# A change to a kernel

A Trainium2 kernel in raw Bass. Each change is traced through the code before it is run; then its result is given, and at the end why.

## The inputs

The reference program's inputs, by name, type and shape:

~~~text
L0_attn_x: float32 [2, 2048, 256]
L0_attn_Wq: float32 [256, 256]
L0_attn_Wk: float32 [256, 256]
L0_attn_Wv: float32 [256, 256]
L0_attn_Wo: float32 [256, 256]
L0_attn_Wqp: float32 [256, 256]
L0_attn_Wkp: float32 [256, 256]
L0_attn_lambda_raw: float32 [16]
L0_ffn_W1: float32 [8, 256, 512]
L0_ffn_b1: float32 [8, 512]
L0_ffn_W3: float32 [8, 256, 512]
L0_ffn_b3: float32 [8, 512]
L0_ffn_W2: float32 [8, 512, 256]
L0_ffn_b2: float32 [8, 256]
L0_ffn_Wg: float32 [256, 8]
L0_ffn_bg: float32 [8]
L0_ffn_Wf: float32 [256, 256]
L0_ffn_bf: float32 [256]
~~~

## The kernel

This version passes the check below. Parts that the changes do not touch are left out, as marked.

~~~python
from collections import namedtuple
from contextlib import ExitStack
import math
import numpy as np
import concourse.bass as bass
from concourse import mybir
F32 = mybir.dt.float32
F32R = mybir.dt.float32r
BF16 = mybir.dt.bfloat16
I32 = mybir.dt.int32
U32 = mybir.dt.uint32
ACT = mybir.ActivationFunctionType
ALU = mybir.AluOpType
AX = mybir.AxisListType
P = 128
B, S, D, H = 2, 2048, 256, 16
HD = D // H
T = B * S
DK = D // P
KINDS = 3
FEAT = KINDS * HD
DUO = 2
GROUPS = H // DUO
HALF = P // DUO
CH = 512
NCH = T // CH
TPC = CH // P
QUAD = 4
NQ = H // QUAD
QC = S // CH
VW = 32
NE, HID, TOPK = 8, 512, 2
NT = T // P
HK = HID // P
SLOT_TILES = T * TOPK // P + NE - 1
ROW, TOKEN, FIRST_EXPERT = D + 2, D, D + 1
NO_TOKEN = 1e6
REGION_TILES = NT + 1
# ... lines 39 to 45 left out
class Region:
    def __init__(self, first, size):
        self.next, self.last = first, first + size
    def place(self, size):
        at, self.next = self.next, self.next + -(-size // 32) * 32
        assert self.next <= self.last
        return at
BASE = 16512
KB = 1024
EVEN, ODD_SIZE = BASE, 40 * KB + 256
PROBS_AT = EVEN + 40 * KB
W1_AT = PROBS_AT + 48 * KB
W3_AT = W1_AT + 32 * KB
ODD = W3_AT + 32 * KB
ATT_SMALL = ODD + ODD_SIZE
# ... lines 61 to 68 stand in the diff
    def sem(self, name):
        return self.stack.enter_context(self.nc.semaphore(f"{self.stage}_{name}"))
    def sb(self, region, name, shape, dt=F32):
        size = math.prod(shape[1:]) * (2 if dt == BF16 else 4)
        return self.nc.alloc_sbuf_tensor_at(f"{self.stage}_{name}", shape, dt, offset=region.place(size))
    def ps(self, name, shape, dt=F32):
        return self.stack.enter_context(self.nc.psum_tensor(f"{self.stage}_{name}", shape, dt))
# ... lines 76 to 79 left out
def pipelined(eng, count, stages, body=2, unrolled=False):
# ... lines 81 to 97 left out
def since(i, first):
    return not isinstance(i, int) or i >= first
# ... lines 100 to 120 left out
PROBS = 6
# ... lines 122 to 130 stand in the diff
    return max(c for c in range(QC) if FIRST[c] <= s)
# ... lines 132 to 140 left out
UNITS = [(s, *unit) for s in range(STEPS) for unit in units_of(s)]
# ... lines 142 to 152 left out
class Maxima:
# ... lines 154 to 157 left out
        self.maxima = n_.sb(small, "maxima", [P, 2, QUAD * TPC, QC])
        self.neg_max = n_.sb(small, "neg_max", [P, 2, QUAD * TPC])
        self.max_row = n_.sb(small, "max_row", [QUAD * TPC, 2, P])
        self.ring = [n_.ps(f"ps_m{i}", [P, CH]) for i in range(2)]
        self.s_made = n_.sem("future_begun")
        self.s_const = n_.sem("future_ready")
        self.s_mt = n_.sem("max_tile_ready")
        self.s_mr = n_.sem("max_tile_read")
        self.s_neg = n_.sem("neg_max_ready")
        self.s_turn = n_.sem("max_turned")
        self.s_row = n_.sem("max_row_ready")
        self.s_placed = [n_.sem(f"max_row_placed{c}") for c in range(QC)]
        groups = [group for n in range(CHUNKS) for group in max_groups(n)]
        self.early = [(*group, e) for group in groups[:EARLY_GROUPS] for e in range(DUO)]
# ... lines 172 to 182 left out
        half = slice(HALF * e, HALF * e + FEAT)
        pe.matmul(bank[:, 0:width], self.queries[g % 2][half, c, r, P * q:P * q + P],
                  self.keys[g % 2][half, k, r, 0:width], start=True, stop=True).then_inc(self.s_mt, 1)
    def take(self, dve, bank, tile, n, r, q, k, e):
        c = n % QC
        dve.wait_ge(self.s_mt, tile + 1)
        width = CH if k < c else P * (q + 1)
        to = self.maxima[:, n % 2, (DUO * e + r) * TPC + q, k:k + 1]
        if k < c:
            dve.tensor_reduce(to, bank[:, 0:width], AX.X, ALU.max).then_inc(self.s_mr, 1)
        else:
            dve.tensor_tensor_reduce(out=bank[:, 0:width], in0=bank[:, 0:width], in1=self.future[:, CH - width:CH], scale=1.0,
                                     scalar=-NO_LIMIT, op0=ALU.add, op1=ALU.max, accum_out=to).then_inc(self.s_mr, 1)
        if tile + 1 == sum(MAX_TILES[m % QC] for m in range(n + 1)):
            dve.wait_ge(self.s_mr, tile + 1)
            if n >= 2:
                dve.wait_ge(self.s_turn, n - 1)
            dve.tensor_reduce(self.neg_max[:, n % 2], self.maxima[:, n % 2, :, 0:c + 1], AX.X, ALU.max,
                              negate=True).then_inc(self.s_neg, 1)
    def turn(self, pe, bank, n, ident):
        pe.wait_ge(self.s_neg, n + 1)
        pe.transpose(bank[0:QUAD * TPC, 0:P], self.neg_max[:, n % 2], ident[:, :]).then_inc(self.s_turn, 1)
# ... lines 205 to 231 left out
    def take_early(self, dve):
        if self.taken == 0:
            dve.wait_ge(self.s_const, 1)
# ... lines 235 to 241 stand in the diff
        ident = n.sb(small, "ident", [P, P])
# ... lines 243 to 249 stand in the diff
        qk = n.sb(late, "qk", [P, 2, 4, CH])
# ... lines 251 to 263 left out
        ps_a = [n.ps(f"ps_a{k}", [P, CH]) for k in range(2)]
        ps_h = n.ps("ps_h", [P, 2, CH])
        ps_q = n.ps("ps_q", [P, 2, CH])
        s_w = n.sem("weights_loaded")
        s_const = n.sem("constants")
# ... lines 269 to 288 left out
        s_absp = n.sem("abs_phase")
# ... lines 290 to 301 stand in the diff
        rows_in = x.rearrange("b (c t p) d -> (b c) p t d", p=P, t=TPC)
        rows_v = v_rows.rearrange("(c t p) w -> c p t w", p=P, t=TPC)
        @block.sync
        def _(sp):
# ... lines 306 to 312 stand in the diff
                             lambda_raw[duo * DUO:(duo + 1) * DUO].rearrange("(o h) -> o h", o=1).to_broadcast([HD, DUO])).then_inc(s_w, 16)
            def load(i, p):
                if since(i, 2):
                    sp.wait_ge(s_xp, 2 * (i - 1))
# ... lines 317 to 323 stand in the diff
                    sp.wait_ge(s_vout, 16 * (i + 1))
                    for kind in range(KINDS):
                        sp.wait_ge(s_out[kind][p], STORED * (i // 2 + 1))
# ... lines 327 to 344 left out
            for kind in range(KINDS):
                for p in range(2):
                    sp.wait_ge(s_out[kind][p], STORED * NCH // 2)
        @block.tensor
# ... lines 349 to 359 stand in the diff
            def project(i, weight, out, p, ready):
                for c in range(2):
                    for k in range(DK):
                        mm = pe.matmul(out[:, c], weights[:, weight, k, c * P:(c + 1) * P], x_t[:, p, k],
# ... lines 364 to 378 left out
            def project_phase(i, p, side):
                if side == Q and since(i, 2):
                    pe.wait_ge(s_ln, 2 * (i - 1))
# ... lines 382 to 394 stand in the diff
                    pe.wait_ge(s_sq, i + 1)
                    if isinstance(i, int) and i == 0:
# ... lines 397 to 404 left out
                for c in range(2):
                    mm = pe.matmul((ps_q, ps_h)[side][:, c], heads_mean[:, :], amp_sq[:, 2 * side + c], start=True, stop=True)
                mm.then_inc(s_norm, 1)
            def send_more(count):
                for _ in range(count):
                    maxima.send_early(pe)
# ... lines 411 to 419 stand in the diff
                (lambda i, p: sum_norm(i, p, K), 2),
# ... lines 421 to 472 left out
        def _(dve):
# ... lines 474 to 476 left out
            dve.wait_ge(s_const, CONSTS)
            dve.tensor_reduce(same_head[:, :].rearrange("p (q h) -> p q h", h=DUO),
                              ident[:, :].rearrange("p (q d h) -> p q h d", d=HD, h=DUO), AX.X, ALU.add).then_inc(s_heads, 1)
            dve.wait_ge(s_heads, 1)
# ... lines 481 to 486 stand in the diff
            dve.wait_ge(s_ones, 2)
            dve.wait_ge(s_lam, 1)
            dve.tensor_scalar(lam_scale[:, :], lam_tanh[:, :], LAMBDA_MAX, None, ALU.mult).then_inc(s_lam, 1)
            dve.wait_ge(s_lam, 2)
            def keep_x(i, p):
# ... lines 492 to 507 stand in the diff
# ... lines 508 to 554 left out
            pipelined(dve, NCH, [
# ... lines 556 to 565 left out
# ... lines 566 to 571 stand in the diff
                (lambda i, p: key_features(i, p, 0), 3),
                (take_early, 1),
# ... lines 574 to 580 stand in the diff
                (turn_early, 1)])
        @block.gpsimd
        def _(pool):
# ... lines 584 to 589 stand in the diff
                      s_amp=s_amp, s_norm=s_norm, s_ln=s_ln)
class Plan:
    def __init__(self):
        self.events = []
        self.free = dict(pe=0, dve=DVE_TAIL, act=TAIL, pool=0)
        self.mode = None
        self.groups = [group for n in range(CHUNKS) for group in max_groups(n)]
        self.unit = self.value = self.group = 0
        self.slots, self.turns, self.settling, self.keeping = [], [], [], []
# ... lines 599 to 602 left out
        self.arrived, self.routed, self.at_step, self.due, self.started = {}, 0, 0, 0, -SPREAD
        self.puts = []
    def run(self, engine, ns, ready):
        self.free[engine] = max(self.free[engine], ready) + ns
        return self.free[engine]
    def matmul(self, mode, ns, ready):
        if mode != self.mode:
            self.free["pe"] += SWITCH
        self.mode = mode
        return self.run("pe", ns, ready) + SEEN
    def unit_at(self, i):
        g, u = divmod(i, len(UNITS))
        s, r, first, last = UNITS[u]
# ... lines 616 to 635 left out
        step = g * STEPS + s
# ... lines 637 to 677 left out
    def turn(self):
        ready = self.matmul("all", 300, self.turn_ready())
        n = self.turns.pop(0)
        self.slots.append(self.run("dve", 280, ready) + SEEN // 2)
        self.placed_at[n] = self.run("pool", 500, self.slots[-1]) + PLACED
        self.events.append(("turn_max", n))
# ... lines 684 to 688 left out
    def keep_inverse(self):
        n = self.keeping.pop(0)[1]
# ... lines 691 to 697 stand in the diff
        if self.at_step:
            return self.due
# ... lines 700 to 718 stand in the diff
        else:
# ... lines 720 to 729 stand in the diff
        return max(self.puts[0][0], self.free["pool"] + PUT_GAP) if self.puts else None
    def put(self):
        due, i, t, r = self.puts.pop(0)
        self.run("pool", PUT, due)
        self.events.append(("put", i, t, r))
    def made(self):
        left = 0
        while self.value < QUADS * STEPS or self.turns or self.group < len(self.groups) or self.routed < NCH or self.puts:
# ... lines 738 to 744 left out
            put, route = self.put_ready(), self.route_ready()
# ... lines 746 to 752 stand in the diff
            ripe = sum(self.probs_ready(step) <= now + 300 for step in range(self.value, self.steps_scored()))
            if left and values is not None and values <= now + 300:
# ... lines 755 to 775 left out
def ring_slots(plan):
    counts = dict.fromkeys(RING_KINDS, 0)
    counts["max"], counts["turn_max"] = DUO * EARLY_GROUPS, EARLY_ROWS
    taken, slots = [("max", counts["max"] - 1), ("max", counts["max"]), (None, 0)], []
    for kind, *_ in plan:
        if kind in counts:
            slots.append((len(taken) % SLOTS_PS, *taken[-SLOTS_PS]))
            counts[kind] += 1
            taken.append((kind, counts[kind]))
    return slots
# ... lines 786 to 798 left out
    def load(self, sp, g, c):
        row, arrived = g // NQ * QC + c, self.loaded[g % 2][c]
        for tile, rows in ((self.queries, self.rows_q), (self.keys, self.rows_k)):
            for e in range(DUO):
                sp.dma_start(tile[g % 2][HALF * e:HALF * e + FEAT, c].rearrange("f r t -> f (r t)").bitcast(F32),
                             rows[row, DUO * (g % NQ) + e]).then_inc(arrived, 16)
        sp.dma_start(self.values[g % 2][:, TPC * c:TPC * c + TPC],
                     self.rows_v[row, :, :, g % NQ * QUAD * VW:(g % NQ + 1) * QUAD * VW]).then_inc(arrived, 16)
def attend(nc, block, small, features, quads, highest, made, out_parts, inv_rows, first_weights, biases, later, routing):
    plan = Plan().made()
    with ExitStack() as stack:
        n_ = Names(nc, stack, "att")
        out_region = Region(OUT_AT - 128, 4 * KB + 128)
        ident, queries, keys, values, s_qkv = features.ident, quads.queries, quads.keys, quads.values, quads.loaded
        probs = n_.sb(Region(PROBS_AT, 48 * KB), "probs", [P, PROBS, QUAD, CH])
        s_mr, s_row, s_m = highest.s_mr, highest.s_row, highest.s_placed
# ... lines 815 to 818 left out
        ps_m = highest.ring + [n_.ps("ps_m2", [P, CH])]
# ... lines 820 to 829 left out
        s_store = [n_.sem(f"out_stored{i}") for i in range(2)]
        s_expert = n_.sem("first_weights_loaded")
        s_bias = n_.sem("expert_biases_loaded")
# ... lines 833 to 840 stand in the diff
                row = HALF * e + FEAT
                eng.dma_start(keys[i][row:row + 1].rearrange("p c r t -> p (c r t)").bitcast(F32),
                              ones[0:QC * DUO * CH // (P // 2)]).then_inc(s_one[i], 16)
# ... lines 844 to 848 left out
        def _(sp):
# ... lines 850 to 867 left out
            for to, rows in biases:
                sp.dma_start(to, rows).then_inc(s_bias, 16)
            routing.keep_rows(sp, QC - 1)
            for i in range(QC + 1, NCH - 1):
# ... lines 872 to 893 stand in the diff
                k = s - FIRST[c]
                r, first, last = units_of(s)[u]
                if (g, s, u) == (0, 0, 0):
                    pe.wait_ge(features.s_ln, 2 * NCH)
# ... lines 898 to 928 left out
            for event, *what in plan:
# ... lines 930 to 933 left out
                elif event == "max":
                    highest.send(pe, take(), *what)
# ... lines 936 to 957 stand in the diff
# ... lines 958 to 961 left out
# ... lines 962 to 976 stand in the diff
        def _(dve):
            slots = ring_slots(plan)
# ... lines 979 to 992 left out
            for event, *what in plan:
# ... lines 994 to 1003 left out
                elif event == "divide":
                    if what == [0]:
                        dve.wait_ge(s_expert, 16 * len(first_weights))
                    routing.divide(dve, *what)
                elif event == "project":
# ... lines 1009 to 1016 stand in the diff
                    routing.give_places(dve, bank, *what)
# ... lines 1018 to 1064 left out
        self.rstd = n.sb(region, "rstd", [P, TPC])
# ... lines 1066 to 1070 left out
        self.s_done = n.sem("rows_normed")
# ... lines 1072 to 1102 left out
def multiply_rows(pe, out, turned, weight):
    for t in range(TPC):
        for k in range(DK):
            mm = pe.matmul(out[:, t], turned[:, k, t * P:(t + 1) * P], weight[:, k],
                           start=(k == 0), stop=(k == DK - 1))
    return mm
def weight_blocks(to, weight):
    return [(to[:, k], weight[:, k * P:(k + 1) * P].rearrange("e p h -> p e h")) for k in range(to.shape[1])]
class RouteConstants:
# ... lines 1112 to 1114 left out
        self.before = n.sb(small, "before", [P, P], BF16)
# ... lines 1116 to 1124 left out
        self.s_const = n.sem("constants")
    def make(self, pool):
# ... lines 1127 to 1133 left out
        pool.affine_select(out=self.before[:, :], in_=self.before[:, :], compare_op=ALU.is_gt, fill=0.0, base=0,
                           pattern=[[1, P]], channel_multiplier=-1).then_inc(self.s_const, 1)
        pool.iota(self.number[:, :], [[1, NE]], base=1, channel_multiplier=0, **inexact).then_inc(self.s_const, 1)
        pool.iota(self.tile_no[:, :], [[1, SLOT_TILES]], base=0, channel_multiplier=0, **inexact).then_inc(self.s_const, 1)
        for tile in (self.starts, self.reached):
# ... lines 1139 to 1145 stand in the diff
        self.out_parts, self.inv_rows, self.sorted_rows = out_parts, inv_rows, sorted_rows
        self.rows_in = x.rearrange("b (c t p) d -> (b c) p t d", p=P, t=TPC)
        self.rows_kept = kept.rearrange("(c t p) d -> c p t d", p=P, t=TPC)
        self.a_raw = n.sb(room, "a_raw", [P, DK, CH])
# ... lines 1150 to 1156 stand in the diff
        self.gates = n.sb(small, "gates", [P, TPC, NE])
        self.rest = n.sb(small, "rest", [P, TPC, NE])
        self.same = n.sb(small, "same", [P, TPC, NE])
        self.col = n.sb(small, "col", [P, TPC])
# ... lines 1161 to 1169 left out
        self.s_last = n.sem("last_weight_loaded")
        self.s_in = n.sem("attention_loaded")
        self.s_xin = [n.sem(f"rows_loaded{i}") for i in range(2)]
# ... lines 1173 to 1181 stand in the diff
        self.s_hot = n.sem("experts_chosen")
        self.s_count = n.sem("counts_ready")
        self.s_place = n.sem("places_ready")
# ... lines 1185 to 1187 left out
        self.steps = 0
    PUTS = 16 * TOPK * TPC
    def load(self, sp, i, s_store, s_kept):
        last = ((i // QC + 1) * NQ - 1) * QC + i % QC
        if i >= 1:
            sp.wait_ge(self.s_y, i * TPC)
        sp.wait_ge(s_store[last % 2], 16 * (last // 2 + 1))
        sp.wait_ge(s_kept[last % 2], 16 * (last // 2 + 1))
        for k in range(DK):
            quads = slice(k * NQ // DK, (k + 1) * NQ // DK)
            raw = self.out_parts[i, quads].rearrange("q (h w) t -> (q h) w t", w=VW)[:, 0:HD]
            sp.dma_start(self.a_raw[:, k], raw).then_inc(self.s_in, 16)
            inverse = self.inv_rows[i, quads].rearrange("q h (o t) -> (q h) o t", o=1).to_broadcast([P // HD, HD, CH])
            sp.dma_start(self.a_inv[:, k], inverse).then_inc(self.s_in, 16)
        if i >= 2:
            sp.wait_ge(self.norm.s_done, (i - 1) * TPC)
        sp.dma_start(self.x_rows[:, i % 2], self.rows_in[i]).then_inc(self.s_xin[i % 2], 16)
# ... lines 1205 to 1225 stand in the diff
        pe.wait_ge(self.s_hot, i + 1)
        counts = bank[:, 0:(TPC + 1) * NE].rearrange("p (t e) -> p t e", e=NE)
        for t in range(TPC + 1):
            if t < TPC:
                mm = pe.matmul(counts[:, t], self.made.before[:, :], self.both[:, t], start=True, stop=(t == 0))
# ... lines 1231 to 1237 left out
    def normalise(self, act, i, h):
# ... lines 1239 to 1243 left out
                act.wait_ge(self.s_stash[p], 16 * (i // 2))
# ... lines 1245 to 1255 stand in the diff
    def step(self, dve, instruction):
        self.steps += 1
        instruction.then_inc(self.s_step, 1)
        dve.wait_ge(self.s_step, self.steps)
    def per_row(self, a):
        return a.rearrange("p (t o) -> p t o", o=1).to_broadcast([P, TPC, NE])
    def per_expert(self, a):
        return a.rearrange("p (o e) -> p o e", o=1).to_broadcast([P, TPC, NE])
# ... lines 1264 to 1268 left out
    def residual(self, dve, bank, i, t):
        p = i % 2
        if t == 0:
# ... lines 1272 to 1289 stand in the diff
        number = self.made.number
# ... lines 1291 to 1320 left out
    def put(self, pool, i, t, r):
        p, tile = i % 2, i * TPC + t
        if (t, r) == (0, 0):
# ... lines 1324 to 1329 stand in the diff
    def make_zeros(self, pool):
# ... lines 1331 to 1336 left out
def route(nc, block, small, routing, loads, bf, keep, sorted_rows):
    tile_expert, tile_in, tile_number, bias_f = keep
    with ExitStack() as stack:
        n = Names(nc, stack, "table")
        made = routing.made
        starts, reached, ones_f, tile_no = made.starts, made.reached, made.ones_f, made.tile_no
        pad_places = n.sb(small, "pad_places", [1, NE], I32)
        count = n.sb(small, "count", [P, NE])
        tiles_i = n.sb(small, "tiles_i", [P, NE], I32)
        tiles = n.sb(small, "tiles", [P, NE])
# ... lines 1347 to 1353 stand in the diff
        s_pad = n.sem("pad_places_ready")
# ... lines 1355 to 1387 left out
    x1, tile_expert, tile_in, tile_number, w1, w3, w2, bias1, bias3, bias2, bias_f = keep
    with ExitStack() as stack:
        n = Names(nc, stack, "exp")
        ident = features.ident
        small, wide = Region(X_AT, 8 * KB), Region(ODD + 16 * KB, 16 * KB)
        rows = n.sb(small, "rows", [P, 4, ROW])
# ... lines 1394 to 1407 left out
        s_const = n.sem("constants")
# ... lines 1409 to 1440 left out
            def load(s, p):
                if since(s, 4):
                    sp.wait_ge(s_xp, s - 3)
                    sp.wait_ge(s_dest, s - 3)
                sp.dma_start(rows[:, p], at(rows_in, entry(sp, tile_in, s, NE * REGION_TILES))).then_inc(s_x[p], 16)
# ... lines 1446 to 1575 left out
        ident, eps = features.ident, routed.eps
        room = Region(PROBS_AT, 64 * KB)
# ... lines 1578 to 1584 left out
        norm = Norm(n, room)
        ps_m = n.ps("ps_m", [P, DK, CH])
        ps_y = [n.ps(f"ps_y{p}", [P, TPC, D]) for p in range(2)]
        s_w = n.sem("weights_loaded")
        s_pick = [n.sem(f"rows_picked{i}") for i in range(2)]
        s_first = n.sem("first_weighted")
        s_shift = n.sem("shift_ready")
# ... lines 1592 to 1595 left out
        s_res = n.sem("residual_ready")
# ... lines 1597 to 1606 left out
            def load(i, p):
                if since(i, 2):
                    sp.wait_ge(s_mix, (i - 1) * TPC)
                for r in range(TOPK):
                    sp.dma_start(picked[:, p, r], at(rows_in[r], i)).then_inc(s_pick[p], 16)
# ... lines 1612 to 1623 left out
            def turn(i, p):
                pe.wait_ge(s_mix, i * TPC + TPC)
                if since(i, 1):
                    pe.wait_ge(s_mt, i)
                turn_rows(pe, ps_m, mixed[:, p], ident[:, :]).then_inc(s_mp, 1)
# ... lines 1629 to 1674 left out
def program(nc, x, Wq, Wk, Wv, Wo, Wqp, Wkp, lambda_raw, W1, b1, W3, b3, W2, b2, Wg, bg, Wf, bf, out):
    scratch = lambda name, shape: nc.dram_tensor(name, shape, F32).ap()
    q_parts = scratch("q_parts", [NCH, KINDS, GROUPS, HD, DUO, CH])
    k_parts = scratch("k_parts", [NCH, KINDS, GROUPS, HD, DUO, CH])
    v_rows = scratch("v_rows", [T, H * VW])
    out_parts = scratch("out_parts", [NCH, NQ, P, CH])
    inv_rows = scratch("inv_rows", [NCH, NQ, QUAD, CH])
    sorted_rows = scratch("sorted_rows", [(NE * REGION_TILES + 1) * P, ROW])
    expert_rows = scratch("expert_rows", [TOPK * T + SLOT_TILES * P, D])
    x1_kept = scratch("x1_kept", [T, D])
    with ExitStack() as stack:
        block = stack.enter_context(nc.Block())
        n = Names(nc, stack, "keep")
        small = Region(SMALL, SMALL_SIZE)
        first, second, low = Region(W1_AT, 32 * KB), Region(W3_AT, 32 * KB), Region(EVEN, 40 * KB)
        w1, w3 = n.sb(first, "w1", [P, DK, NE, HID]), n.sb(low, "w3", [P, DK, NE, HID])
        bias3, bias2 = n.sb(Region(ODD, 16 * KB), "bias3", [P, NE, HID]), n.sb(low, "bias2", [P, NE, D])
# ... lines 1692 to 1715 stand in the diff
        attention.close()
        routed = route(nc, block, small, routing, len(later), bf, (tile_expert, tile_in, tile_number, bias_f), sorted_rows)
# ... lines 1718 to 1739 left out
~~~

## The check

Each version is built for the chip and then run in the instruction-level simulator with its race detector on. The run must end, and the outputs must be finite and agree with the reference within bounds. A version can fail by a data race, a semaphore race, a deadlock, NaN or inf, wrong values, a read of memory that it has not written, or a refusal by the build. The simulator fills memory that was never written with NaN and refuses most reads of bytes that still belong to an earlier tile. The race detector takes semaphore waits and drains, with what follows from them, as order. Queue order serves between TensorE's matmuls and transposes, except in the row-tile case below; on another engine it does not order a compute instruction's write after an earlier compute instruction's read, whatever the distance. It also counts as data races, when nothing orders them, two engines on one PSUM bank and 32-partition quadrant, reads included; two matmuls from different row tiles of one tiling mode into one bank and quadrant; and two Pool instructions in which different Q7 cores both read or both write the same 16 partitions, the cores being counted from each operand's start partition. A wait on an engine's compute instruction covers its earlier compute instructions. Most reads of SBUF or PSUM bytes last written under another tensor's name are refused, padding included.

## Change 1, to the kernel above

~~~diff
--- before.py
+++ after.py
@@ -61,8 +61,8 @@
 OUT_AT = ATT_SMALL + 4 * KB + 128
 X_AT = ODD + NT * ROW * 4
 WO_AT = ATT_SMALL + 8 * KB + 128
-SMALL = WO_AT + 2 * KB
-SMALL_SIZE = 5600
+SMALL = WO_AT + KB
+SMALL_SIZE = 6624
 class Names:
     def __init__(self, nc, stack, stage):
         self.nc, self.stack, self.stage = nc, stack, stage
@@ -122,9 +122,11 @@
 BATCH = 2
 AHEAD = 3
 SUMS = QUAD * CH // P
-RING_KINDS = ("max", "turn_max", "project", "turn", "gates", "count")
-ROUTE = ([("divide",)] + [("project", t) for t in range(TPC)] + [("root",), ("scale",), ("normalise", 0), ("normalise", 1)]
-         + [("turn", k) for k in range(DK)] + [("gates",), ("exp",), ("choose",), ("count",)])
+RING_KINDS = ("max", "turn_max", "fold_turn", "fold", "project", "count")
+FOLD = [("fold_turn",), ("fold",)]
+ROUTE = ([("divide",)] + [("project", t) for t in range(TPC)]
+         + [("root",), ("scale",), ("exp",), ("normalise", 0), ("choose",), ("normalise", 1), ("count",)])
+FIRST_LOADED = 50000
 LOADED, SPREAD, PUT_GAP, PUT = 10000, 125000, 700, 1300
 SWITCH, SEEN, PLACED, SETTLED, KEPT, EAGER, TAIL, DVE_TAIL = 200, 200, 2200, 4500, 800, 300, 9000, 15000
 def chunk_of(s):
@@ -235,7 +237,7 @@
         for _ in range(DUO):
             tile, self.taken = self.taken, self.taken + 1
             self.take(dve, self.ring[tile % len(self.ring)], tile, *self.early[tile])
-def prepare(nc, block, small, x, Wq, Wk, Wv, Wqp, Wkp, lambda_raw, q_parts, k_parts, v_rows, first_quad, maxima):
+def prepare(nc, block, small, x, Wq, Wk, Wv, Wqp, Wkp, lambda_raw, Wg, centred, from_x, q_parts, k_parts, v_rows, first_quad, maxima):
     with ExitStack() as stack:
         n = Names(nc, stack, "pre")
         early, late = Region(PROBS_AT, 48 * KB), Region(W1_AT, ATT_SMALL - W1_AT)
@@ -243,7 +245,9 @@
         x_rows = n.sb(early, "x_rows", [P, 2, TPC, D])
         x_t = n.sb(early, "x_t", [P, 2, DK, CH])
         weights = n.sb(early, "weights", [P, 4, DK, D])
-        weight_v = n.sb(early, "weight_v", [P, DK, D])
+        weight_v = n.sb(early, "weight_v", [P, DK, D + NE])
+        raw_gate = n.sb(early, "raw_gate", [P, DK, NE])
+        mean_of_rows = n.sb(early, "mean_of_rows", [P, P])
         soft = n.sb(early, "soft", [P, 4, CH])
         v_sb = n.sb(early, "v_sb", [P, TPC, H, VW])
         heads_mean = n.sb(early, "heads_mean", [P, P])
@@ -290,12 +294,14 @@
         s_wave = [n.sem("cosine_ready"), n.sem("sine_ready")]
         s_an = n.sem("amp_normed")
         s_feat = n.sem("features_ready")
+        s_mean = n.sem("gate_mean")
+        s_gate = n.sem("gate_centred")
         s_vp = n.sem("v_projected")
         s_v = n.sem("v_ready")
         s_out = [[n.sem(f"features_stored{kind}_{i}") for i in range(2)] for kind in range(KINDS)]
         s_vout = n.sem("v_stored")
-        CONSTS = 4
-        WEIGHT_LOADS = 16 * (5 + GROUPS)
+        CONSTS = 5
+        WEIGHT_LOADS = 16 * (6 + GROUPS)
         Q, K = 0, 1
         STORED = 32
         HERE = P // (DUO * HD)
@@ -306,7 +312,8 @@
             sp.dma_start(x_rows[:, 0], rows_in[0]).then_inc(s_x[0], 16)
             for w, src in enumerate((Wq, Wk, Wqp, Wkp)):
                 sp.dma_start(raw_weights[:, w], src.rearrange("(k p) n -> p k n", p=P)).then_inc(s_w, 16)
-            sp.dma_start(weight_v[:, :], Wv.rearrange("(k p) n -> p k n", p=P)).then_inc(s_w, 16)
+            sp.dma_start(weight_v[:, :, 0:D], Wv.rearrange("(k p) n -> p k n", p=P)).then_inc(s_w, 16)
+            sp.dma_start(raw_gate[:, :], Wg.rearrange("(k p) n -> p k n", p=P)).then_inc(s_w, 16)
             for duo in range(GROUPS):
                 rows = slice(duo % HERE * DUO * HD, (duo % HERE + 1) * DUO * HD)
                 sp.dma_start(lam[rows, duo // HERE:duo // HERE + 1],
@@ -317,7 +324,7 @@
                 if since(i, 1):
                     sp.dma_start(x_rows[:, p], at(rows_in, i)).then_inc(s_x[p], 16)
             def store_v(i, p):
-                sp.wait_ge(s_v, 2 * i + 2)
+                sp.wait_ge(s_v, 2 * TPC * (i + 1))
                 sp.dma_start(at(rows_v, i), v_sb[:, :].rearrange("p t h w -> p t (h w)")).then_inc(s_vout, 16)
             def load_first_quad(i, p):
                 if i < QC:
@@ -349,11 +356,14 @@
         def _(pe):
             pe.wait_ge(s_const, CONSTS)
             pe.wait_ge(s_w, WEIGHT_LOADS)
+            for k in range(DK):
+                mm = pe.matmul(maxima.ring[0][:, 0:NE], mean_of_rows[:, :], raw_gate[:, k], start=(k == 0), stop=(k == DK - 1))
+            mm.then_inc(s_mean, 1)
             def turn(i, p):
                 pe.wait_ge(s_x[p], 16 * ((i >> 1) + 1))
                 for k in range(DK):
                     if since(i, 1):
-                        pe.wait_ge(s_v, 2 * i + (k - 1))
+                        pe.wait_ge(s_v, 2 * TPC * i + 2 * (k - 1))
                     for t in range(TPC):
                         mm = pe.transpose(ps_a[k][:, t * P:(t + 1) * P], x_rows[:, p, t, k * P:(k + 1) * P], ident[:, :])
                     mm.then_inc(s_xp, 1)
@@ -382,13 +392,15 @@
                 if side == K or since(i, 1):
                     pe.wait_ge(s_tanh, 2 * i + side)
                 project(i, 2 + side, ps_h, p, s_pp)
-            def project_v(i, p):
-                for half in range(2):
-                    for t in range(2):
-                        tokens = slice((2 * half + t) * P, (2 * half + t + 1) * P)
-                        for k in range(DK):
-                            mm = pe.matmul(ps_a[half][:, t * D:(t + 1) * D], x_t[:, p, k, tokens], weight_v[:, k],
-                                           start=(k == 0), stop=(k == DK - 1))
+            def project_v(i, p, half):
+                if half == 0 and isinstance(i, int) and i == 0:
+                    pe.wait_ge(s_gate, 2)
+                for t in range(2 * half, 2 * half + 2):
+                    if half == 1:
+                        pe.wait_ge(s_v, 2 * (TPC * i + t - 1))
+                    for k in range(DK):
+                        mm = pe.matmul(ps_a[t % 2][:, 0:D + NE], x_t[:, p, k, t * P:(t + 1) * P], weight_v[:, k],
+                                       start=(k == 0), stop=(k == DK - 1))
                     mm.then_inc(s_vp, 1)
             def sum_norm(i, p, side):
                 if side == Q:
@@ -411,9 +423,10 @@
             pipelined(pe, NCH, [
                 (lambda i, p: project_qk(i, p, Q), 1),
                 (lambda i, p: project_phase(i, p, Q), 1),
+                (lambda i, p: project_v(i, p, 0), 1),
                 (lambda i, p: project_qk(i, p, K), 1),
                 (lambda i, p: project_phase(i, p, K), 1),
-                (project_v, 1),
+                (lambda i, p: project_v(i, p, 1), 1),
                 (lambda i, p: send_more(FIRST_MORE) if i == NCH - 1 else None, 2),
                 (lambda i, p: sum_norm(i, p, Q), 2),
                 (turn, 0),
@@ -481,6 +494,10 @@
             dve.tensor_scalar(heads_mean[:, :].rearrange("p (q d h) -> p q d h", d=HD, h=DUO),
                               same_head[:, :].rearrange("p (q o h) -> p q o h", o=1, h=DUO).to_broadcast([P, HERE, HD, DUO]),
                               1.0 / HD, None, ALU.mult).then_inc(s_heads, 1)
+            dve.wait_ge(s_mean, 1)
+            mean = maxima.ring[0][:, 0:NE].rearrange("p (o e) -> p o e", o=1).to_broadcast([P, DK, NE])
+            for to in (centred[:, :], weight_v[:, :, D:D + NE]):
+                dve.tensor_tensor(to, raw_gate[:, :], mean, ALU.subtract).then_inc(s_gate, 1)
             dve.memset(v_sb[:, :, :, :], 0.0).then_inc(s_ones, 1)
             dve.wait_ge(s_ones, 1)
             dve.memset(v_sb[:, :, :, HD:HD + 1], 1.0).then_inc(s_ones, 1)
@@ -492,16 +509,16 @@
                 for k in range(DK):
                     dve.wait_ge(s_xp, 2 * i + k + 1)
                     if since(i, 2):
-                        dve.wait_ge(s_vp, 2 * (i - 1))
+                        dve.wait_ge(s_vp, TPC * (i - 1))
                         dve.wait_ge(s_pp, 2 * (i - 1))
                     dve.tensor_copy(x_t[:, p, k], ps_a[k][:, :]).then_inc(s_xt, 1)
-            def keep_v(i, p):
-                for half in range(2):
-                    dve.wait_ge(s_vp, 2 * i + half + 1)
-                    if since(i, 1):
+            def keep_v(i, p, half):
+                for t in range(2 * half, 2 * half + 2):
+                    dve.wait_ge(s_vp, TPC * i + t + 1)
+                    if t == 0 and since(i, 1):
                         dve.wait_ge(s_vout, 16 * i)
-                    dve.tensor_copy(v_sb[:, 2 * half:2 * half + 2, :, 0:HD].rearrange("p t h d -> p (t h) d"),
-                                    ps_a[half][:, :].rearrange("p (t d) -> p t d", d=HD)).then_inc(s_v, 1)
+                    dve.tensor_copy(v_sb[:, t, :, 0:HD], ps_a[t % 2][:, 0:D].rearrange("p (h d) -> p h d", d=HD)).then_inc(s_v, 1)
+                    dve.tensor_copy(from_x[:, TPC * i + t], ps_a[t % 2][:, D:D + NE]).then_inc(s_v, 1)
             def keep_qk(i, p, side):
                 dve.wait_ge(s_qkp, 2 * i + side + 1)
                 if since(i, 2):
@@ -566,6 +583,7 @@
                 (take_early, 1),
                 (lambda i, p: query_features(i, p, 0), 3),
                 (take_early, 1),
+                (lambda i, p: keep_v(i, p, 0), 1),
                 (lambda i, p: keep_qk(i, p, K), 1),
                 (take_early, 1),
                 (lambda i, p: take_absolute(i, p, K), 1),
@@ -574,7 +592,7 @@
                 (lambda i, p: abs_phase(i, p) if i < NCH - 1 else None, 2),
                 (take_early, 1),
                 (lambda i, p: query_features(i, p, 1), 3),
-                (keep_v, 1),
+                (lambda i, p: keep_v(i, p, 1), 1),
                 (lambda i, p: amplitudes(i, p) if i == NCH - 1 else None, 1),
                 (lambda i, p: key_features(i, p, 1), 3),
                 (keep_x, 0),
@@ -584,6 +602,7 @@
             pool.memset(consts[:, 0:1], math.pi / 2).then_inc(s_const, 1)
             pool.memset(consts[:, 1:2], AMP_EPS).then_inc(s_const, 1)
             pool.memset(consts[:, 2:3], 1.0).then_inc(s_const, 1)
+            pool.memset(mean_of_rows[:, :], 1.0 / D).then_inc(s_const, 1)
             identity(pool, ident[:, :], s_const_made, s_const)
             maxima.make(pool)
         return Features(ident=ident, s_vout=s_vout, s_out=s_out, stored=STORED * NCH // 2, s_vp=s_vp, s_v=s_v, s_qk=s_qk,
@@ -691,7 +710,9 @@
         self.events.append(("keep_inverse", n))
         g, c = divmod(n, QC)
         if g % NQ == NQ - 1:
-            self.arrived[g // NQ * QC + c] = self.free["pe"] + LOADED
+            self.arrived[g // NQ * QC + c] = self.free["pe"] + (LOADED if n >= NQ * QC else FIRST_LOADED)
+    def route_steps(self):
+        return FOLD + ROUTE if self.routed == 0 else ROUTE
     def route_due(self):
         if self.routed not in self.arrived:
             return None
@@ -700,19 +721,19 @@
         return max(self.due, self.arrived[self.routed], self.started + SPREAD if self.routed < QC else 0)
     def route_ready(self):
         due = self.route_due()
-        if due is None or ROUTE[self.at_step][0] not in RING_KINDS:
+        if due is None or self.route_steps()[self.at_step][0] not in RING_KINDS:
             return due
         return max(due, self.slot_ready(1))
     def route(self):
-        i, due = self.routed, self.route_due()
-        kind, *part = ROUTE[self.at_step]
+        i, due, steps = self.routed, self.route_due(), self.route_steps()
+        kind, *part = steps[self.at_step]
         if self.at_step == 0:
             self.started = self.free["pe"]
         self.events.append((kind, i, *part))
-        after, took = dict(divide=("dve", 1250), project=("dve", 800), root=("act", 1600), scale=("dve", 500), normalise=("act", 1200),
-                           turn=("act", 650), gates=("dve", 900), exp=("act", 1600), choose=("dve", 5000), count=("dve", 1200))[kind]
+        after, took = dict(fold_turn=("dve", 700), fold=("dve", 300), divide=("dve", 1250), project=("dve", 1100), root=("act", 2900),
+                           scale=("dve", 1400), exp=("act", 300), normalise=("act", 1050), choose=("dve", 3600), count=("dve", 1150))[kind]
         if kind in RING_KINDS:
-            ns = dict(project=920, turn=600, gates=2000, count=500)[kind]
+            ns = dict(fold_turn=700, fold=900, project=930, count=400)[kind]
             due = self.matmul("all", ns, max(due, self.slot_ready(1)))
             self.slots.append(self.run(after, took, due) + SEEN // 2)
             last = self.slots[-1]
@@ -720,10 +741,16 @@
             last = self.run(after, took, due) + SEEN
         if kind == "project" and part[0] == TPC - 1:
             last = self.run("dve", 900, 0) + SEEN
-        between = kind in ("project", "turn") and ROUTE[self.at_step + 1][0] == kind
-        self.due = 0 if between else last
+        if kind == "exp":
+            self.hold = last
+        if kind == "normalise":
+            last = self.hold if part[0] == 0 else self.chosen
+        if kind == "choose":
+            self.chosen = last
+            last = 0
+        self.due = 0 if kind == "project" and part[0] < TPC - 1 else last
         self.at_step += 1
-        if self.at_step == len(ROUTE):
+        if self.at_step == len(steps):
             self.puts += [(last, i, t, r) for t in range(TPC) for r in range(TOPK)]
             self.routed, self.at_step = i + 1, 0
     def put_ready(self):
@@ -746,7 +773,7 @@
             if put is not None and put <= now:
                 self.put()
                 continue
-            if route is not None and route <= now + (EAGER if ROUTE[self.at_step][0] in RING_KINDS else 0):
+            if route is not None and route <= now + (EAGER if self.route_steps()[self.at_step][0] in RING_KINDS else 0):
                 self.route()
                 continue
             scores, values, maxima, turn = self.scores_ready(), self.values_ready(), self.max_ready(), self.turn_ready()
@@ -833,8 +860,9 @@
         s_sums = [n_.sem(f"sums_moved{i}") for i in range(2)]
         s_inv = n_.sem("inverse_ready")
         s_kept = [n_.sem(f"inverse_stored{i}") for i in range(2)]
-        vacated = {"max": s_mr, "turn_max": s_row, "project": routing.s_res, "turn": routing.s_nt, "gates": routing.s_shift,
-                   "count": routing.s_place}
+        vacated = {"max": s_mr, "turn_max": s_row, "fold_turn": routing.s_kept_t, "fold": routing.s_folded,
+                   "project": routing.s_res, "count": routing.s_place}
+        parts = {"project": 2}
         def put_ones(eng, i):
             eng.wait_ge(s_made, 1)
             for e in range(DUO):
@@ -872,22 +900,20 @@
                 routing.load(sp, i, s_store, s_kept)
                 routing.keep_rows(sp, i - 1)
             routing.keep_rows(sp, NCH - 2)
+            routing.load(sp, NCH - 1, s_store, s_kept)
             sp.wait_ge(s_pv, QUADS * STEPS)
             sp.wait_ge(s_scores, QUADS * len(UNITS))
-            for to, rows in later[:2]:
-                sp.dma_start(to, rows).then_inc(routing.s_last, 16)
-            routing.load(sp, NCH - 1, s_store, s_kept)
-            for to, rows in later[2:]:
+            for to, rows in later:
                 sp.dma_start(to, rows).then_inc(routing.s_last, 16)
             routing.keep_rows(sp, NCH - 1)
         @block.tensor
         def _(pe):
-            pe.wait_ge(features.s_v, 2 * NCH)
+            pe.wait_ge(features.s_v, 2 * TPC * NCH)
             slots = ring_slots(plan)
             def take():
                 buffer, kind, count = slots.pop(0)
                 if kind is not None:
-                    pe.wait_ge(vacated[kind], count)
+                    pe.wait_ge(vacated[kind], count * parts.get(kind, 1))
                 return ps_m[buffer]
             def scores(g, s, u):
                 c = chunk_of(s)
@@ -936,22 +962,20 @@
                 elif event == "turn_max":
                     highest.turn(pe, take(), *what, ident)
                 elif event == "project":
-                    if what == [0, 0]:
-                        pe.wait_ge(s_expert, 16 * len(first_weights))
                     routing.project(pe, take(), *what)
-                elif event == "turn":
-                    routing.turn(pe, take(), *what, ident)
-                elif event == "gates":
-                    routing.project_gates(pe, take(), *what)
+                elif event == "fold_turn":
+                    pe.wait_ge(s_expert, 16 * len(first_weights))
+                    routing.turn_weight(pe, take(), ident)
+                elif event == "fold":
+                    routing.fold(pe, take())
                 elif event == "count":
                     routing.count_before(pe, take(), *what)
         @block.scalar
         def _(act):
             act.wait_ge(features.s_vout, 16 * NCH)
-            act.wait_ge(features.s_vp, 2 * NCH)
+            act.wait_ge(features.s_vp, TPC * NCH)
             act.wait_ge(features.s_norm, 2 * NCH)
             act.wait_ge(features.s_amp, NCH)
-            slots = ring_slots(plan)
             def exponential(g, s, u):
                 step = g * STEPS + s
                 r, first, last = units_of(s)[u]
@@ -962,15 +986,12 @@
                 act.activation(probs[:, step % PROBS, DUO * r:DUO * r + DUO, first:last], score_tile(unit, first, last),
                                ACT.Exp, scale=SCALE).then_inc(s_exp, 1)
             for event, *what in plan:
-                bank = ps_m[slots.pop(0)[0]] if event in RING_KINDS else None
                 if event == "scores":
                     exponential(*what)
                 elif event == "root":
                     routing.root(act, *what)
                 elif event == "normalise":
                     routing.normalise(act, *what)
-                elif event == "turn":
-                    routing.keep_turned(act, bank, *what)
                 elif event == "exp":
                     routing.exponential(act, *what)
         @block.vector
@@ -1009,8 +1030,10 @@
                     routing.residual(dve, bank, *what)
                 elif event == "scale":
                     routing.scale_and_shift(dve, *what)
-                elif event == "gates":
-                    routing.shift_logits(dve, bank, *what)
+                elif event == "fold_turn":
+                    routing.keep_turned(dve, bank)
+                elif event == "fold":
+                    routing.keep_folded(dve, bank)
                 elif event == "choose":
                     routing.choose(dve, *what)
                 elif event == "count":
@@ -1139,7 +1162,7 @@
             pool.iota(tile[:, :], [[REGION_TILES * P, NE]], base=0, channel_multiplier=0, **inexact).then_inc(self.s_const, 1)
 class Routing:
     def __init__(self, nc, stack, small, features, made, x, out_parts, inv_rows, kept, keep, sorted_rows):
-        self.weight, self.wo, self.wg, self.bias_g = keep
+        self.weight, self.centred, self.from_x, self.bias_g = keep
         n = Names(nc, stack, "route")
         room = Region(W3_AT, 32 * KB)
         self.made, self.features = made, features
@@ -1150,7 +1173,9 @@
         self.a_inv = n.sb(room, "a_inv", [P, DK, CH])
         self.x_rows = n.sb(room, "x_rows", [P, 2, TPC, D])
         self.x1 = n.sb(room, "x1", [P, 2, TPC, ROW])
-        self.x1_t = n.sb(room, "x1_t", [P, DK, CH])
+        self.wo = n.sb(room, "wo", [P, DK, D + NE])
+        self.wo_t = n.sb(room, "wo_t", [P, DK, D])
+        self.passed = n.sb(room, "passed", [P, SLOT_TILES, NE])
         self.zeros = n.sb(room, "zeros", [P, ROW])
         self.norm = Norm(n, small)
         self.shift = n.sb(small, "shift", [P, TPC])
@@ -1173,9 +1198,10 @@
         self.s_at = n.sem("attention_t_ready")
         self.s_y = n.sem("projected")
         self.s_res = n.sem("residual_ready")
-        self.s_np = n.sem("x1_turned")
-        self.s_nt = n.sem("x1_t_ready")
-        self.s_g = n.sem("gates_projected")
+        self.s_turned = n.sem("weight_turned")
+        self.s_kept_t = n.sem("weight_t_ready")
+        self.s_fold = n.sem("weight_folded")
+        self.s_folded = n.sem("folded_kept")
         self.s_step = n.sem("routing_step")
         self.s_shift = n.sem("logits_shifted")
         self.s_e = n.sem("gates_exp")
@@ -1205,21 +1231,32 @@
     def keep_rows(self, sp, i):
         sp.wait_ge(self.norm.s_done, (i + 1) * TPC)
         sp.dma_start(self.rows_kept[i], self.x1[:, i % 2, :, 0:D]).then_inc(self.s_stash[i % 2], 16)
+    def turn_weight(self, pe, bank, ident):
+        for k in range(DK):
+            for m in range(DK):
+                mm = pe.transpose(bank[:, k * D + m * P:k * D + m * P + P], self.wo[:, m, k * P:(k + 1) * P], ident[:, :])
+        mm.then_inc(self.s_turned, 1)
+    def keep_turned(self, dve, bank):
+        dve.wait_ge(self.s_turned, 1)
+        dve.tensor_copy(self.wo_t[:, :].rearrange("p k d -> p (k d)"), bank[:, :]).then_inc(self.s_kept_t, 1)
+    def fold(self, pe, bank):
+        pe.wait_ge(self.s_kept_t, 1)
+        for m in range(DK):
+            for k in range(DK):
+                mm = pe.matmul(bank[:, m * NE:(m + 1) * NE], self.wo_t[:, k, m * P:(m + 1) * P], self.centred[:, k],
+                               start=(k == 0), stop=(k == DK - 1))
+        mm.then_inc(self.s_fold, 1)
+    def keep_folded(self, dve, bank):
+        dve.wait_ge(self.s_fold, 1)
+        dve.tensor_copy(self.wo[:, :, D:D + NE], bank[:, 0:DK * NE].rearrange("p (k e) -> p k e", e=NE)).then_inc(self.s_folded, 1)
     def project(self, pe, bank, i, t):
         if t == 0:
             pe.wait_ge(self.s_at, i + 1)
+        if i == 0:
+            pe.wait_ge(self.s_folded, 1)
         for k in range(DK):
-            mm = pe.matmul(bank[:, 0:D], self.a_raw[:, k, t * P:(t + 1) * P], self.wo[:, k], start=(k == 0), stop=(k == DK - 1))
+            mm = pe.matmul(bank[:, 0:D + NE], self.a_raw[:, k, t * P:(t + 1) * P], self.wo[:, k], start=(k == 0), stop=(k == DK - 1))
         mm.then_inc(self.s_y, 1)
-    def turn(self, pe, bank, i, k, ident):
-        if k == 0:
-            pe.wait_ge(self.norm.s_done, (i + 1) * TPC)
-        for t in range(TPC):
-            mm = pe.transpose(bank[:, t * P:(t + 1) * P], self.x1[:, i % 2, t, k * P:(k + 1) * P], ident[:, :])
-        mm.then_inc(self.s_np, 1)
-    def project_gates(self, pe, bank, i):
-        pe.wait_ge(self.s_nt, DK * (i + 1))
-        multiply_rows(pe, bank[:, 0:TPC * NE].rearrange("p (t e) -> p t e", e=NE), self.x1_t, self.wg).then_inc(self.s_g, 1)
     def count_before(self, pe, bank, i):
         if i == 0:
             pe.wait_ge(self.made.s_const, self.made.COUNT)
@@ -1245,11 +1282,6 @@
         for t in range(h * TPC // 2, (h + 1) * TPC // 2):
             act.activation(self.x1[:, p, t, 0:D], self.x_rows[:, p, t], ACT.Identity, scale=self.norm.rstd[:, t:t + 1],
                            bias=self.shift[:, t:t + 1]).then_inc(self.norm.s_done, 1)
-    def keep_turned(self, act, bank, i, k):
-        act.wait_ge(self.s_np, DK * i + k + 1)
-        if k == 0 and i >= 1:
-            act.wait_ge(self.s_g, i)
-        act.copy(self.x1_t[:, k], bank[:, :]).then_inc(self.s_nt, 1)
     def exponential(self, act, i):
         act.wait_ge(self.s_shift, i + 1)
         act.activation(self.gates[:, :], self.gates[:, :], ACT.Exp).then_inc(self.s_e, 1)
@@ -1272,18 +1304,18 @@
             dve.wait_ge(self.s_xin[p], 16 * (i // 2 + 1))
         dve.wait_ge(self.s_y, i * TPC + t + 1)
         dve.tensor_tensor(self.x_rows[:, p, t], bank[:, 0:D], self.x_rows[:, p, t], ALU.add).then_inc(self.s_res, 1)
-        dve.wait_ge(self.s_res, i * TPC + t + 1)
+        dve.tensor_tensor(self.gates[:, t], bank[:, D:D + NE], self.from_x[:, i * TPC + t], ALU.add).then_inc(self.s_res, 1)
+        dve.wait_ge(self.s_res, 2 * (i * TPC + t + 1))
         dve.bn_stats(self.norm.stats[:, t], self.x_rows[:, p, t]).then_inc(self.norm.s_stats, 1)
         if t == TPC - 1:
             self.norm.variance(dve, i)
     def scale_and_shift(self, dve, i):
         self.norm.scale_and_shift(dve, i, self.shift, self.s_shifted)
-    def shift_logits(self, dve, bank, i):
-        logits = bank[:, 0:TPC * NE].rearrange("p (t e) -> p t e", e=NE)
-        dve.wait_ge(self.s_g, i + 1)
-        self.step(dve, dve.tensor_tensor(self.gates[:, :], logits, self.per_expert(self.bias_g[:, :]), ALU.add))
-        self.step(dve, dve.tensor_reduce(self.col[:, :], self.gates[:, :], AX.X, ALU.max))
-        dve.tensor_tensor(self.gates[:, :], self.gates[:, :], self.per_row(self.col[:, :]), ALU.subtract).then_inc(self.s_shift, 1)
+        gates = self.gates[:, :]
+        self.step(dve, dve.tensor_tensor(gates, gates, self.per_row(self.norm.rstd[:, :]), ALU.mult))
+        self.step(dve, dve.tensor_tensor(gates, gates, self.per_expert(self.bias_g[:, :]), ALU.add))
+        self.step(dve, dve.tensor_reduce(self.col[:, :], gates, AX.X, ALU.max))
+        dve.tensor_tensor(gates, gates, self.per_row(self.col[:, :]), ALU.subtract).then_inc(self.s_shift, 1)
     def choose(self, dve, i):
         p, mine = i % 2, slice(i * TPC, i * TPC + TPC)
         gates, rest, same, col, hot = self.gates, self.rest, self.same, self.col, self.hot
@@ -1324,6 +1356,7 @@
             if i == 0:
                 self.make_zeros(pool)
             pool.wait_ge(self.s_token, i + 1)
+            pool.wait_ge(self.norm.s_done, (i + 1) * TPC)
             pool.wait_ge(self.s_place, i + 1)
         pool.indirect_dma_start(out=self.sorted_rows, out_offset=bass.IndirectOffsetOnAxis(ap=self.places[:, r, tile:tile + 1], axis=0),
                                 in_=self.x1[:, p, t], in_offset=None).then_inc(self.s_put[p], 16)
@@ -1347,7 +1380,7 @@
         ends = n.sb(small, "ends", [P, NE])
         owner = n.sb(small, "owner", [P, SLOT_TILES])
         moved = n.sb(small, "moved", [P, SLOT_TILES])
-        passed = routing.x1_t[:, :].rearrange("p k c -> p (k c)")[:, 0:SLOT_TILES * NE].rearrange("p (t e) -> p t e", e=NE)
+        passed = routing.passed
         s_bf = n.sem("last_bias_loaded")
         s_padded = n.sem("pads_written")
         s_tables = n.sem("tile_tables_ready")
@@ -1692,24 +1725,24 @@
         high = Region(PROBS_AT, 48 * KB)
         w2, bias1 = n.sb(high, "w2", [P, HK, NE, D]), n.sb(high, "bias1", [P, NE, HID])
         x1 = n.sb(second, "x1", [P, NT, D])
-        wo = n.sb(Region(WO_AT, 2 * KB), "wo", [P, DK, D])
-        bias_f = n.sb(Region(WO_AT, 2 * KB), "bias_f", [P, D])
-        wg, bias_g = n.sb(small, "wg", [P, DK, NE]), n.sb(small, "bias_g", [P, NE])
+        bias_f = n.sb(Region(WO_AT, KB), "bias_f", [P, D])
+        centred, from_x, bias_g = n.sb(small, "centred", [P, DK, NE]), n.sb(small, "from_x", [P, NT, NE]), n.sb(small, "bias_g", [P, NE])
         weight = n.sb(small, "weight", [P, TOPK, NT])
         tile_expert, tile_in = n.sb(small, "tile_expert", [1, SLOT_TILES], I32), n.sb(small, "tile_in", [1, SLOT_TILES], I32)
         tile_number = n.sb(small, "tile_number", [P, SLOT_TILES])
         quads = Quads(nc, stack, q_parts, k_parts, v_rows)
-        first_weights = [(wo[:, :], Wo.rearrange("(k p) n -> p k n", p=P)), (wg[:, :], Wg.rearrange("(k p) n -> p k n", p=P)),
-                         (bias_g[:, :], bg.partition_broadcast(P))] + weight_blocks(w1, W1)
         biases = [(to[:, :].rearrange("p e h -> p (e h)"), rows.rearrange("e h -> (e h)").partition_broadcast(P))
                   for to, rows in ((bias2, b2), (bias1, b1), (bias3, b3))]
         attention = ExitStack()
         att_small = Region(ATT_SMALL, 4 * KB)
         highest = Maxima(nc, attention, att_small, quads)
-        features = prepare(nc, block, small, x, Wq, Wk, Wv, Wqp, Wkp, lambda_raw, q_parts, k_parts, v_rows,
+        features = prepare(nc, block, small, x, Wq, Wk, Wv, Wqp, Wkp, lambda_raw, Wg, centred, from_x, q_parts, k_parts, v_rows,
                            lambda sp, c: quads.load(sp, 0, c), highest)
         made = RouteConstants(nc, stack, small)
-        routing = Routing(nc, stack, small, features, made, x, out_parts, inv_rows, x1_kept, (weight, wo, wg, bias_g), sorted_rows)
+        routing = Routing(nc, stack, small, features, made, x, out_parts, inv_rows, x1_kept,
+                          (weight, centred, from_x, bias_g), sorted_rows)
+        first_weights = [(routing.wo[:, :, 0:D], Wo.rearrange("(k p) n -> p k n", p=P)),
+                         (bias_g[:, :], bg.partition_broadcast(P))] + weight_blocks(w1, W1)
         later = weight_blocks(w2, W2) + biases[1:]
         attended = attend(nc, block, att_small, features, quads, highest, made, out_parts, inv_rows, first_weights,
                           weight_blocks(w3, W3) + biases[:1], later, routing)
~~~

### Trace

1. Hunks in order.
 - SMALL moves down by 1024 bytes and grows to 6624.
 - RING_KINDS and ROUTE drop turn and gates; FOLD (fold_turn, fold) is added.
 - prepare: weight_v is widened to D+NE. raw_gate and mean_of_rows are new. s_mean and s_gate are new. CONSTS is 5, WEIGHT_LOADS 16*(6+GROUPS).
 - V projection goes per token tile through ps_a[t % 2], in two stages; from_x[:, TPC*i+t] is filled. The s_v and s_vp counts change.
 - Plan: route_steps, hold, chosen, new times.
 - attend: vacated and parts; order of the last loads; the s_expert wait; ACT loses its ring events.
 - Routing: wo, wo_t and passed replace x1_t in room. turn_weight and fold are added. residual also fills gates. The logit shift joins scale_and_shift. put waits on s_done.
 - program: wo leaves WO_AT; centred and from_x enter small.

2. Space. Old end of small: WO_AT+2048+5600 = WO_AT+7648. New end: WO_AT+1024+6624 = WO_AT+7648. Users: wg (64) becomes centred (64), and from_x adds 32*8*4 = 1024, exactly the growth. bias_f is 1024 bytes and fits its KB. In room: a_raw 4096, a_inv 4096, x_rows 8192, x1 8256, wo 2112, wo_t 2048, passed 71*32 = 2272, zeros 1056. The sum is 32128 of 32768. The early region grows by 64+64+512 = 640 bytes.

3. Gate mean. Pool increments s_const for three memsets, the identity and now mean_of_rows: 5 = CONSTS. Loads on s_w: four weights, Wv, Wg, and GROUPS, so 6+GROUPS. PE sums raw_gate/256 over both k into ring[0], so every partition holds the column mean. DVE waits s_mean, which follows PE's s_w wait, so raw_gate has landed. Each subtraction has one PSUM input and 1/D is exact. Does an early maximum overwrite ring[0] before DVE reads it? PE waits `s_gate, 2` in project_v(0, p, 0), ahead of the printed send_more; closed.

4. V counts. Eight s_v increments fall per chunk. At i=0, t=2 waits 2*(0+1) = 2, both copies from ps_a[0]; t=3 waits 4. At i=3, t=2 waits 26 = 24+2. Turn of chunk 1, k=0, waits 8-2 = 6: tile 2's copies; k=1 waits 8: tile 3's. keep_x for i=7 waits s_vp 24, chunks 0 to 5, and x_t[:, 1] was last used by chunk 5. store_v waits 8(i+1), 64 at the end. attend's PE wait is 64 and ACT's is 32. All agree. A 264-column fp32 output stays in one bank.

5. Could the new PE wait hang? PE in half 1 needs DVE's keep_v(i, 0), which needs s_vp 4i+1 and 4i+2, issued by PE before project_qk K. DVE stages printed before it are query_features(i,p,0) at lag 3 and take_early. Lag 3 uses norms that PE sums at lag 2, one iteration earlier. send_more at lag 2 with i = NCH-1 comes an iteration after the last lag-1 stage. Part of the DVE stage list is left out; the printed stages form no cycle.

6. `from_x[:, TPC * i + t]`: what is i? since() admits a non-integer, so a rolled loop may pass an expression. Parity p indexes most tiles and `at()` serves DRAM. The body of pipelined is left out. The same DVE list uses `abs_phase(i, p) if i < NCH - 1 else None`, which reads naturally with integers but does not prove them. The point stays a residual risk: an index that the builder may or may not accept.

7. Algebra. The norm has no gain, and (r-mean)*rstd @ Wg = rstd * (r @ centred). With r = a@Wo + x, the two parts are a@(Wo@centred) and x@centred. turn_weight puts Wo[mP+c, kP+j] at partition j, column k*D+m*P+c. fold sums over k and j, giving rows mP.. of Wo@centred. In fold, the m=1 start clears only bits, not m=0's finished data, as the Trainium skill's PSUM page states. keep_folded writes wo[:, k, D:], read as project's extra columns. Token order (c t p) is the same in both parts.

8. Ring. fold_turn covers 512 columns, one bank, vacated by s_kept_t 1; fold by s_folded 1. project has two s_res increments, hence parts 2: the third project is free at s_res 6, and residual's own wait is 2*(iTPC+t+1). ACT no longer reads any ring bank. PE and DVE pop in plan order, and DVE has branches for both folds. The plan's `hold` is set at exp before normalise 0, `chosen` at choose before normalise 1.

9. Fold order: fold_turn waits s_expert on PE, DVE waits s_turned, fold waits s_kept_t, project of i=0 waits s_folded. The DVE write into wo's last eight columns touches no DMA byte. wo and wo_t overlay prepare's late region, as w1 does in the same first_weights list; the SP waits before those loads are left out.

10. gates reuse. residual(i) writes gates after choose(i-1) read it on DVE. PE's project(i, 0) waits s_at i+1, made by DVE's divide(i) after choose(i-1) and count(i-1); residual then waits s_y. A wait on an engine's compute instruction covers its earlier compute instructions, so this is ordered. The rstd product follows the s_res waits, and shift already needs rstd in scale_and_shift, so a wait for it belongs there; Norm's lines are left out. from_x was written by DVE, and PE's s_v 64 wait followed by s_y orders the read.

11. The removed turn/gates path carried s_done from ACT to DVE and Pool. Pool regains it: `pool.wait_ge(self.norm.s_done, (i + 1) * TPC)`. DVE rewriting rstd and shift follows ACT's root(i+1), later on ACT than normalise(i). If root itself writes rstd, ACT needs order after its own read. Attention exponentials between chunks give it through s_exp, PE and the next scores wait. For the last chunk keep_rows(NCH-2) waits s_done before load(NCH-1). Closed as far as printed.

12. Final loads: load(NCH-1) now precedes the s_pv wait and needs only s_y 28 and the stores of the last quad, none of which depends on `later`. All later loads still follow both attention waits. passed has its own bytes and name, and the old view of x1_t is gone.

13. No certain fault remains. The riskiest new access is DVE's gates[:, t] write over the previous chunk's gates, closed by `pe.wait_ge(self.s_at, i + 1)` and the s_y wait. Residual risks are the index of from_x in a possibly rolled loop and the unseen DVE stages. The forecast is that the version passes.

Verdict before the run: it passes the check (chance of passing: 75 in 100).

### Result

The version passed the check. It also gave the right result on a Trainium2 chip.

## Why change 1 passed

A near version failed with a data race:

~~~text
RaceCondition: Single-core race (core 0)
READ(route_x1_1722) without proper synchronization with prior op WRITE(route_x1_1722) which is Activation instruction #459, but this READ is only synchronized with Activation instructions through #458. The current op is SDMA packets on SWDGE queue 0 (qPoolDynamic) engines 0,1,2,3,4,5,6,7,8,9,10,11,12,13,14,15 (#109 on engine 0).
[cut]
~~~

From that version to this one:

~~~diff
--- before.py
+++ after.py
@@ -1357,4 +1357,5 @@
                 self.make_zeros(pool)
             pool.wait_ge(self.s_token, i + 1)
+            pool.wait_ge(self.norm.s_done, (i + 1) * TPC)
             pool.wait_ge(self.s_place, i + 1)
         pool.indirect_dma_start(out=self.sorted_rows, out_offset=bass.IndirectOffsetOnAxis(ap=self.places[:, r, tile:tile + 1], axis=0),
~~~

The place most easily broken is the indirect DMA in `put`, which reads `self.x1[:, p, t]`. ACT writes columns 0 to D of that tile in `normalise`. In the old kernel `s_place` covered those writes: `turn` on PE waited `s_done` at `(i + 1) * TPC`, its transposes fed `project_gates`, those logits fed the softmax and `choose`, and the count followed. The change computes the logits from `bank[:, D:D + NE]` and `from_x`, so `choose` and `count` no longer depend on the normalised rows. ROUTE even issues `("normalise", 1)` after `("choose",)`.

`pool.wait_ge(self.norm.s_done, (i + 1) * TPC)` restores the order. Each chunk gives TPC = 4 increments, so chunk 0 needs 4 and chunk 7 needs 32, which is every row tile before its first put.

The near version lacks only that line. Its message shows SDMA packets on the Pool's SWDGE queue reading `route_x1_1722` after Activation instruction #459 wrote it, with order only through #458. The write is likely one of the `normalise` activations; the message does not name the source line. The deciding rule, that a DMA's read needs proper synchronization with the prior write of those bytes by another engine, comes from the message; the Trainium skill's overview likewise says that engines synchronise only through semaphores.

The trace in hindsight. The forecast was right. Step 11 decided it: it named the removed path that carried `s_done` to Pool and quoted the wait that replaces it. Step 13 ranked the `gates` write as riskiest instead, though the near version broke at step 11's place.

Step 12 is false in "needs only s_y 28 and the stores of the last quad". `load` also waits `self.norm.s_done` at (7 - 1) * 4 = 24, and waits `s_kept` besides `s_store`. The preceding `keep_rows(sp, NCH - 2)` waits `s_done` 28, so nothing hangs.

Steps 5, 9, 10 and 11 rested partly on left-out lines: the other DVE stages, the SP waits, `divide` raising `s_at`, and Norm. The pass settles step 6's doubt about indexing `from_x` and step 2's unsummed early region for this build.

To carry over. When a change takes a computation off the path through a tile, list each remaining reader of that tile on other engines, DMAs included, and check that a wait still covers its writer where the removed path used to carry that order.
